# A change to a kernel

A Trainium2 kernel in raw Bass. Each change is traced through the code before it is run; then its result is given, and at the end why.

## The inputs

From the reference program:

~~~python
kernel_name = 'mk_conv_preact_d4_conv_nhwc16_r4_50ad56'
~~~

The reference program's inputs, by name, type and shape:

~~~text
x: float32 [4, 128, 128, 16]
L0_conv_h0: float32 [16, 16, 1, 1]
L0_conv_numerators: float32 [4, 16, 16, 8, 8]
L0_conv_denumerator: float32 [16, 16, 8, 8]
L1_conv_Wq: float32 [8, 8, 16, 4096]
L1_conv_bq: float32 [4096]
L1_conv_Wk: float32 [8, 8, 16, 4096]
L1_conv_bk: float32 [4096]
L1_conv_Wv: float32 [8, 8, 16, 4096]
L1_conv_bv: float32 [4096]
L1_conv_ln_scale: float32 [16]
L1_conv_ln_bias: float32 [16]
L1_conv_Wout: float32 [8, 8, 64, 1024]
L1_conv_bout: float32 [1024]
L2_conv_filters: float32 [3, 3, 16, 16]
L2_conv_bias: float32 [16]
L3_conv_h0: float32 [16, 16, 1, 1]
L3_conv_numerators: float32 [4, 16, 16, 8, 8]
L3_conv_denumerator: float32 [16, 16, 8, 8]
~~~

## The kernel

This version passes the check below. Parts that the changes do not touch are left out, as marked.

~~~python
from contextlib import ExitStack
import numpy as np
import concourse.bass as bass
from concourse import mybir
ALU = mybir.AluOpType
ACT = mybir.ActivationFunctionType
AX = mybir.AxisListType
F32 = mybir.dt.float32
def allocators(nc, ctx, prefix):
    sems = []
    def clear():
        nc.clear_and_free_semaphores(sems)
        nc.all_engine_barrier()
    ctx.callback(clear)
    def sb(name, shape, dt=F32):
        return ctx.enter_context(nc.sbuf_tensor(prefix + name, shape, dt))
    def ps(name, shape):
        return ctx.enter_context(nc.psum_tensor(prefix + name, shape, F32))
    def sem(name):
        sems.append(nc.alloc_semaphore(name=prefix + name))
        return sems[-1]
    return sb, ps, sem
L, FW, B, C = 128, 64, 4, 16
LAGS = 4
HALF = L // 2
# ... lines 26 to 65 left out
    for par in range(2):
# ... lines 67 to 75 left out
def patch_tables():
# ... lines 77 to 88 left out
    for n, m in enumerate((q, k)):
        for d in range(2):
            two[n, 0, 64 * d:64 * d + 64, d] = m
    pix, grp = np.arange(128) % 64, np.arange(128) % 16 // 2
# ... lines 93 to 99 stand in the diff
def split_high(eng, out, src):
    return eng.activation(out, src, ACT.Copy)
def split_low(eng, out, src, high):
    return eng.tensor_tensor(out, src, high.bitcast(F32), ALU.subtract)
# ... lines 104 to 106 left out
    return pe.matmul(out, w[1], x[0], start=False, stop=last)
def store_filters(eng, scratch, stage, stored, pair, jp, piece):
# ... lines 109 to 115 stand in the diff
    LAG_GROUPS = {1: range(0, 3), 2: range(3, 6), 3: range(6, 8)}
    SLOT_UNITS = {4: range(0, 3), 5: range(3, 6), 6: range(6, 9), 7: range(9, 12), 8: range(12, 16)}
    LAST = 3
    KB, PIECES = L // 8, 8
    with ExitStack() as ctx:
        sb, ps, sem = allocators(nc, ctx, "f_")
        taps_ab = sb("taps_ab", [65, UNITS, 2, PAIRS])
        taps_q = sb("taps_q", [65, 17, 128])
        taps_p = sb("taps_p", [128, 2, L])
# ... lines 125 to 131 stand in the diff
                                      for n in range(4))
# ... lines 133 to 139 stand in the diff
        h0s = early[0:65, 896:1408].rearrange("p (y i j) -> p y i j", y=2, i=C)
        h0_taps = early[0:65, 1408:1920].rearrange("p (u n) -> p u n", u=UNITS)
        ab = ps("ab", [128, 16, 2, 2, PAIRS])
        ring = [ps(f"ring{k}", [128, 512]) for k in range(4)]
        raw_in, consts_in, h0_in = sem("raw_in"), sem("consts_in"), sem("h0_in")
        taps_in, chunk_ready, rows_ready = sem("taps_in"), sem("chunk_ready"), sem("rows_ready")
        turned, turned_out, edges_set, taps_ready = sem("turned"), sem("turned_out"), sem("edges_set"), sem("taps_ready")
# ... lines 147 to 151 left out
        tables_in, stats_ready = sem("tables_in"), sem("stats_ready")
        image_in = [sem(f"image_in{b}") for b in range(B)]
        block = ctx.enter_context(nc.Block())
# ... lines 155 to 172 left out
        def _(sp):
            for layer in range(2):
                for ab_ in range(2):
                    src = io[("den", "num")[ab_] + str(layer)].rearrange("(t a) b p q -> t (a b) (p q)", t=2)
                    for t in range(2):
                        sp.dma_start(raw[:, layer * 4 + ab_ * 2 + t, :], src[t]).then_inc(raw_in, 16)
            sp.dma_start(ident, const["ident"]).then_inc(raw_in, 16)
            sp.dma_start(inv_h[:], const["inv_h"]).then_inc(consts_in, 16)
            sp.dma_start(respread_raw[:], const["respread"]).then_inc(consts_in, 16)
            for layer in range(2):
                h0 = io[f"h0{layer}"].rearrange("i j a b -> (a b) (i j)")
                sp.dma_start(h0s[:, layer], h0.broadcast_to([65, 256])).then_inc(h0_in, 16)
            sp.dma_start(taps_q[:], const["taps_q"].rearrange("k (b m) -> k b m", b=17)).then_inc(taps_in, 16)
            sp.dma_start(taps_p[:], const["taps_p"].rearrange("k (o n) -> k o n", o=2)).then_inc(taps_in, 16)
# ... lines 187 to 192 stand in the diff
                store_filters(sp, scratch, stage, stored, pair, jp, piece)
# ... lines 194 to 200 left out
            for piece in range(PIECES):
                store(UNITS // 2 - 1, 0, piece)
# ... lines 203 to 209 stand in the diff
            mm.then_inc(chunk_ready, 1)
        def second_axis(q, octet):
# ... lines 212 to 214 left out
            for part in range(2):
                if octet < SETS - 1:
                    for r in range(4):
                        mm = nc.tensor.matmul(ab[:, 4 * r:4 * r + 4, part], taps_p[32 * r:32 * r + 32, part],
                                              rows[32 * r:32 * r + 32, 4 * octet:4 * octet + 4], start=True, stop=True)
                else:
                    mm = nc.tensor.matmul(ab[:, 0, part], taps_p[0:32, part], rows[0:32, 16], start=True, stop=True)
# ... lines 222 to 400 left out
            def reciprocal(q, blk):
                if blk >= NB:
                    return
                n, f, s = q * NB + blk, width(blk), blk % DEEP
                dve.wait_ge(mag_ready, n + 1)
                nc.vector.reciprocal(rec[:, s, 0:f], mag[:, s, 0:f]).then_inc(rec_ready, 1)
# ... lines 407 to 468 left out
KB, RING, NEAR = L // 2 // LAGS, 4, 11
EVEN, ODD, SUM = range(3)
EARLY = 2
def filter_tensor(nc, name):
    return nc.sbuf_tensor(name, [128, RING, 3, C, 2, 4 * KB], F32)
def image_stats(nc, image, stats, b):
    for g in range(8):
# ... lines 476 to 482 stand in the diff
def sum_filters(eng, filt, k):
    even, odd, both = (filt[0:64, k, phase, :, :, 0:4 * NEAR] for phase in range(3))
    return eng.tensor_tensor(both, even, odd, ALU.add)
def filters_of(filt, k, phases, lower, column, first):
    some = filt[64 * lower:64 * lower + 64, k, phases, :, column, 0:4 * (NEAR if phases.start == SUM else KB)]
    if first:
        return some.rearrange("p h j (n s) -> p (h j) n s", s=4)[:, :, :, 1:4]
    return some.rearrange("p h j n -> p (h j) n")
# ... lines 491 to 497 stand in the diff
    POINTS, HALVES_DONE = 11, 6
    SPREAD = (0, 1, 2, 3, 5, 6, 7, 8)
    LAST_PAIR, FETCH_AT = 7, 5
    LAST_BATCH = RING * (N_BATCHES - 1)
# ... lines 502 to 507 stand in the diff
        if i % 3 == 2:
            ROW_ORDER.append((1, i // 3))
    ROW_ORDER += [(1, i) for i in range(C // 3, C)]
    LAST_EVEN = max(v for v, (par, i) in enumerate(ROW_ORDER) if par == 0)
    FIRST_LOAD_AT = LAST_EVEN + 3
# ... lines 513 to 519 stand in the diff
        dev = sb("dev", [128, 32, 2])
        spread = sb("spread", [128, 32, 2])
        mean = sb("mean", [128, 32])
# ... lines 523 to 528 stand in the diff
        rows = shifted[:, RING - 1]
        cols = spare[:].rearrange("p a r n -> p (a r n)").rearrange("p (i b h) -> p i b h", i=C, b=B)
        total = spare[:, 0].rearrange("p r n -> p (r n)").rearrange("p (k m t) -> p k m t", k=RING, t=HALF)
        out = spare[:, 1].rearrange("p r n -> p (r n)")[:, 0:RING * B * L].rearrange("p (k b t q) -> p k b t q", k=RING, b=B, q=2)
        prod = filt[:].rearrange("p k h j c n -> p (k h j c n)")[:, 0:2 * C * B * L].rearrange("p (o j n) -> p o j n", o=2, j=C)
        acc = [[ps(f"acc{k}{phase}", [128, 2 * B, HALF]) for phase in range(3)] for k in range(2)]
        direct = [ps(f"direct{k}", [128, B, L]) for k in range(2)]
        turn = [a[:].rearrange("p (b g) t -> p b (g t)", b=B) for a in (*acc[0], acc[1][2])]
        freq = [acc[1][k][:].rearrange("p (b g) t -> p b (g t)", b=B) for k in range(2)]
        tot = direct[1][:].rearrange("p b f -> p (b f)")[:, 0:64]
        img = [a[:].rearrange("p (j g) t -> p j (g t)", j=4) for a in (*acc[0], *acc[1])] + [a[:] for a in direct]
        zeroed = sem("zeroed")
        sum_ready, mean_ready, dev_ready, sq_ready = sem("sum_ready"), sem("mean_ready"), sem("dev_ready"), sem("sq_ready")
        spread_ready, var_ready, std_ready, rstd_ready = sem("spread_ready"), sem("var_ready"), sem("std_ready"), sem("rstd_ready")
# ... lines 543 to 547 left out
        filt_summed, rows_summed, turned, edge_set = (sem(n) for n in ("filt_summed", "rows_summed", "turned", "edge_set"))
        progress, odd_out, both_ready, parted, acc_out = (sem(n) for n in ("progress", "odd_out", "both_ready", "parted", "acc_out"))
# ... lines 550 to 556 stand in the diff
            return v > LAST_EVEN and v % 2 == 1
        def store_rows(eng, v, par, i, c):
            eng.dma_start(scratch["spectrum"][c, i, par * FW:(par + 1) * FW],
                          rows[FW * c:FW * (c + 1), v % 4].rearrange("p b q t -> p (b q t)")).then_inc(rows_stored[v % 4], 16)
        def load_rows(eng, g, k, s):
            at = scratch["spectrum"].rearrange("c i s n -> (c i) (s n)")[:, 4 * B * ROW * g + B * ROW * s:4 * B * ROW * g + B * ROW * (s + 1)]
            eng.dma_start(shifted[:, k, s].rearrange("p b q t -> p (b q t)")[:, 0:RUN],
                          bass.AP(tensor=at.tensor, offset=at.offset + 1, ap=[[L * B * ROW, 2 * C], [1, LAGS], [1, RUN]])).then_inc(rows_in[k], 16)
# ... lines 565 to 573 left out
        def _(sp):
# ... lines 575 to 617 left out
            for place, pieces in enumerate((range(0, 12), range(12, 24), range(24, 32))):
                for m in pieces:
                    sp.wait_ge(progress, POINTS * (LAST_BATCH + 1 + place) + max(0, m - pieces[0] - 1))
# ... lines 621 to 623 left out
            for c in range(2):
                at = slice(4 * (LAST_BATCH - GROUPS // 2), FW - 4)
                sp.dma_start(prod[FW * c + at.start:FW * c + at.stop, 1], scratch["products"][FW + at.start:FW + at.stop, :, c]).then_inc(late_in, 16)
            sp.wait_ge(acc_out, GROUPS)
# ... lines 628 to 633 stand in the diff
                if i >= 4:
                    pe.wait_ge(cols_ready, i - 3)
                for b in range(B):
                    mm = nc.tensor.transpose(turn[i % 4][:, b], image[:, b, :, i], ident[:])
                mm.then_inc(turn_ready, 1)
            nc.tensor.matmul(tot.rearrange("p (n s) -> p n s", s=2), average[:],
                             stats[:].rearrange("p n (s k) -> p n s k", k=3)[:, :, :, 1], start=True, stop=True).then_inc(sum_ready, 1)
# ... lines 641 to 676 left out
            def group(n, k):
# ... lines 678 to 691 left out
                if g:
                    pe.wait_ge(turned, 2 * g)
                pe.wait_ge(rows_summed, g + 1)
                product(k, SUM)
# ... lines 696 to 705 stand in the diff
            pe.wait_ge(inv_in, 16)
            pe.wait_ge(even_in, 16 * C)
            pe.wait_ge(acc_out, GROUPS - 1)
            for u in range(3):
                back(u, 0)
            pe.wait_ge(acc_out, GROUPS)
            for u in range(3, AHEAD):
                back(u, 0)
            pe.wait_ge(odd_in, 16 * C)
            pe.wait_ge(late_in, 16 * 2)
            pe.wait_ge(last_in, 16 * 8)
# ... lines 717 to 725 stand in the diff
                pool.wait_ge(filt_in[k], 64 * (n + 1))
                sum_filters(nc.gpsimd, filt, k).then_inc(filt_summed, 1)
            for k in range(EARLY):
                sum_of_filters(0, k)
            pool.wait_ge(freq_ready, 2 * C)
            for n in range(N_BATCHES):
                for k in range(RING):
                    if RING * n + k >= EARLY:
                        sum_of_filters(n, k)
# ... lines 735 to 740 stand in the diff
            dve.memset(rows[:, :, :, :, 0:LAGS].rearrange("p k b q t -> p (k b q) t"), 0.0).then_inc(zeroed, 1)
            nc.vector.memset(odd[:, :, :, 0:1], 0.0).then_inc(edge_set, 1)
            sample = stats[:].rearrange("p n (s k) -> p n s k", k=3)
            dve.wait_ge(sum_ready, 1)
            nc.vector.tensor_reduce(mean[:], tot.rearrange("p (n s) -> p n s", s=2), AX.X, ALU.add).then_inc(mean_ready, 1)
            dve.wait_ge(mean_ready, 1)
            nc.vector.tensor_tensor(dev[:], sample[:, :, :, 1], mean[:].unsqueeze(2).broadcast_to([128, 32, 2]),
                                    ALU.subtract).then_inc(dev_ready, 1)
# ... lines 749 to 780 left out
            def finish(n, k):
                dve.wait_ge(progress, POINTS * (RING * n + k + 1))
                dve.wait_ge(both_ready, RING * n + k + 1)
                nc.vector.tensor_tensor(out[:, k, :, :, 1], acc_of(k, SUM), both[:, k % 2], ALU.subtract).then_inc(parted, 1)
                late = out[:, k].rearrange("p b t q -> p b (t q)")[:, :, FAR_AT:]
                dve.wait_ge(parted, RING * n + k + 1)
                nc.vector.tensor_tensor(late, late, direct[k % 2][:, :, 0:FAR], ALU.add).then_inc(acc_out, 1)
            dve.wait_ge(edge_set, 1)
            for n in range(N_BATCHES):
# ... lines 790 to 799 stand in the diff
                stage, stored = staged
                for at in range(4, 8):
                    store_filters(act, scratch, stage, stored, LAST_PAIR, 1, at)
# ... lines 803 to 805 left out
            nc.scalar.activation(std[:], var[:], ACT.Sqrt, bias=eps[:, 0:1]).then_inc(std_ready, 1)
# ... lines 807 to 837 left out
            def store(n, k):
# ... lines 839 to 842 left out
            for g in range(GROUPS):
# ... lines 844 to 846 left out
                if g < GROUPS - 1:
                    store(*divmod(g, RING))
# ... lines 849 to 854 stand in the diff
                    act.dma_start(out_dram[b], image[:, b]).then_inc(out_stored, 16)
                act.wait_ge(out_stored, 16 * B)
PATCHES = 1024
N = 512
def slabs(w):
    return w.rearrange("r s c (d n) -> d (s c) r n", d=8)
def moments_tensors(sb, ps):
    return (sb("average", [128, 128]), sb("eps", [128, 1]), sb("stats", [128, B, 8, 6]), sb("dev", [128, B, 16]),
# ... lines 863 to 958 stand in the diff
    USED_AT = {v: n for n, v in enumerate(USE_ORDER)}
# ... lines 960 to 966 stand in the diff
        bias = [sb(f"bias_{n}", [128, 8, 4]) for n in "qkv"]
        scale_shift = sb("scale_shift", [128, 8, 2])
        bout = sb("bout", [128, 8])
        eps = sb("eps", [128, 1])
# ... lines 971 to 973 left out
        with nc.sbuf_tensor(tag + "spill", [128, SPILLED, N], F32) as spill:
# ... lines 975 to 978 left out
        bank = [ps(f"bank{k}", [128, N]) for k in range(8)]
# ... lines 980 to 984 left out
        xs = raw[:, 1]
# ... lines 986 to 994 left out
        added_up, mean_done, centred, squared, paired, squares_added, var_done, std_ready, inverted = (sem(n) for n in (
            "added_up", "mean_done", "centred", "squared", "paired", "squares_added", "var_done", "std_ready", "inverted"))
        v_done, spilled, normed_ready, affine_ready, used = (sem(n) for n in ("v_done", "spilled", "normed_ready", "affine_ready", "used"))
        out_in = [sem(f"out_in{k}") for k in range(2)]
        out_high, out_low, tile_done, acc_done, summed, stored, rest_in = (sem(n) for n in (
            "out_high", "out_low", "tile_done", "acc_done", "summed", "stored", "rest_in"))
        xs_in, scaled, x_high, x_low = sem("xs_in"), sem("scaled"), sem("x_high"), sem("x_low")
        block = ctx.enter_context(nc.Block())
        @block.sync
        def _(sp):
# ... lines 1005 to 1040 left out
            for half in range(2):
# ... lines 1042 to 1048 left out
                if half == 0:
                    for g in range(2):
                        sp.wait_ge(low[g], STEPS + 6)
# ... lines 1052 to 1057 stand in the diff
                    if half == 0 and j == 16:
                        sp.wait_ge(x_low, 2)
                        load_query_or_key(K, 1, 0)
                    if j == 31:
                        sp.wait_ge(out_low, 32 * half + 29)
                        sp.dma_start(rest_of_x, scratch["patches"][half]).then_inc(rest_in, 16)
# ... lines 1064 to 1068 left out
        def _(pe):
# ... lines 1070 to 1503 left out
def local_conv(nc, io, image, tables, scratch, const, tag):
    with ExitStack() as ctx:
        sb, ps, sem = allocators(nc, ctx, tag)
        xt = sb("xt", [128, 8, PATCHES])
# ... lines 1508 to 1514 stand in the diff
        edge = sb("edge", [96, B, 16, L])
        res = sb("res", [128, 3, 4, L])
        acc = [ps(f"acc{k}", [128, 4, L]) for k in range(3)]
        turn = [ps(f"turn{k}", [128, 4, 128]) for k in range(3)]
        zeroed, w_in, ident_in, bias_in = sem("zeroed"), sem("w_in"), sem("ident_in"), sem("bias_in")
        edge_in = [sem(f"edge_in{b}") for b in range(B)]
        acc_done, res_ready, turned, moved = sem("acc_done"), sem("res_ready"), sem("turned"), sem("moved")
        xt_in = [sem(f"xt_in{b}") for b in range(B)]
        average_in, stats_ready, step, sum_ready = sem("average_in"), sem("stats_ready"), sem("step"), sem("sum_ready")
        std_ready, normed, border = sem("std_ready"), sem("normed"), sem("border")
        tables_in, image_ready = sem("tables_in"), sem("image_ready")
        sample = stats[:].rearrange("p b r (s k) -> p b (r s) k", k=3)
        block = ctx.enter_context(nc.Block())
        @block.sync
        def _(sp):
            for b in range(B):
                sp.dma_start(xt[:, :, 256 * b:256 * b + 256], scratch["patches"][b // 2][:, :, 256 * (b % 2):256 * (b % 2) + 256]
                             ).then_inc(xt_in[b], 16)
            sp.dma_start(average[:], const["average_groups"]).then_inc(average_in, 16)
            sp.wait_ge(border, 2)
            for b in range(B):
                sp.wait_ge(normed, b + 1)
                for dy in range(3):
                    for side in range(2):
                        rows = padded[16 * 7:128] if side == 0 else padded[0:16]
                        sp.dma_start(edge[32 * dy + 16 * side:32 * dy + 16 * side + 16, b],
                                     rows[:, b, 2 * side:2 * side + 16, dy:dy + L]).then_inc(edge_in[b], 16)
            sp.dma_start(average_2[:], const["average"]).then_inc(tables_in, 16)
            sp.dma_start(fwd_w[:], const["fwd_w"]).then_inc(tables_in, 16)
            sp.wait_ge(tables_in, 32)
        @block.gpsimd
        def _(pool):
            pool.memset(band[:], 0.0)
            pool.memset(cross[:], 0.0).then_inc(zeroed, 1)
            pool.memset(padded[:, :, 0:18:17, :], 0.0).then_inc(border, 1)
            pool.wait_ge(border, 1)
            pool.memset(padded[:, :, :, 0:L + 2:L + 1], 0.0).then_inc(border, 1)
        @block.scalar
        def _(act):
            act.wait_ge(zeroed, 1)
            for s in range(8):
                for dx in range(3):
                    at = s + dx - 1
                    if 0 <= at < 8:
                        act.dma_start(band[C * at:C * at + C, :, C * s:C * s + C],
                                      io["filters3"][:, dx].rearrange("y i j -> i y j")).then_inc(w_in, 16)
            for dy in range(3):
                act.dma_start(cross[32 * dy:32 * dy + 16, 0:C], io["filters3"][dy, 0]).then_inc(w_in, 16)
                act.dma_start(cross[32 * dy + 16:32 * dy + 32, 7 * C:8 * C], io["filters3"][dy, 2]).then_inc(w_in, 16)
            act.dma_start(ident[:], const["ident"]).then_inc(ident_in, 16)
            for s in range(8):
                act.dma_start(bias[C * s:C * s + C, :], io["bias3"].rearrange("(c o) -> c o", o=1)).then_inc(bias_in, 16)
            act.wait_ge(step, 6)
            nc.scalar.activation(std[:], var[:], ACT.Sqrt, bias=eps[:, 0:1]).then_inc(std_ready, 1)
            for t in range(16):
                b, w4 = t // 4, t % 4
                act.wait_ge(turned, t + 1)
                nc.scalar.activation(image[:, b, 32 * w4:32 * w4 + 32, :].rearrange("h w c -> h (w c)"),
                                     turn[t % 3][:].rearrange("h a n -> h (a n)"), ACT.Copy).then_inc(moved, 1)
        @block.tensor
        def _(pe):
            pe.wait_ge(average_in, 16)
            pe.wait_ge(stats_ready, 8 * B)
            nc.tensor.matmul(tot[:], average[:], sample[:, :, :, 1], start=True, stop=True).then_inc(sum_ready, 1)
            pe.wait_ge(step, 5)
            nc.tensor.matmul(tot[:], average[:], spread[:], start=True, stop=True).then_inc(sum_ready, 1)
            pe.wait_ge(border, 2)
            pe.wait_ge(w_in, 16 * 28)
            pe.wait_ge(ident_in, 16)
            def turn_tile(t):
                pe.wait_ge(res_ready, t + 1)
                if t >= 3:
                    pe.wait_ge(moved, t - 2)
                for k in range(4):
                    mm = nc.tensor.transpose(turn[t % 3][:, k], res[:, t % 3, k], ident[:])
                mm.then_inc(turned, 1)
            for t in range(16):
                b, w4 = t // 4, t % 4
                if t >= 3:
                    pe.wait_ge(res_ready, t - 2)
                pe.wait_ge(normed, b + 1)
                for dy in range(3):
                    nc.tensor.matmul(acc[t % 3][:], band[:, dy], padded[:, b, 4 * w4 + 1:4 * w4 + 5, dy:dy + L],
                                     start=dy == 0, stop=False)
                if w4 == 0:
                    pe.wait_ge(edge_in[b], 16 * 6)
                nc.tensor.matmul(acc[t % 3][:], cross[:], edge[:, b, 4 * w4:4 * w4 + 4], start=False, stop=True).then_inc(acc_done, 1)
                if t >= 1:
                    turn_tile(t - 1)
            turn_tile(15)
        @block.vector
        def _(dve):
# ... lines 1607 to 1645 left out
            dve.wait_ge(image_ready, B)
def build(nc, io, const, out):
    scratch = {
        "filters": nc.dram_tensor("filters_dram", (GROUPS, 128, 8, 2, 256), F32, kind="Internal").ap(),
        "spectrum": nc.dram_tensor("spectrum_dram", (2, C, L, B * ROW), F32, kind="Internal").ap(),
        "products": nc.dram_tensor("products_dram", (L, C, 2, B * L), F32, kind="Internal").ap(),
# ... lines 1652 to 1671 stand in the diff
        tables = tables_tensors(sb)
# ... lines 1673 to 1679 stand in the diff
    "L1_conv_ln_scale": "ln_scale", "L1_conv_ln_bias": "ln_bias", "L1_conv_Wout": "Wout", "L1_conv_bout": "bout",
# ... lines 1681 to 1683 left out
def kernel(**inputs):
# ... lines 1685 to 1689 left out
    arrays, io, const = {}, {}, {}
    for name, short in INPUTS.items():
        a = _np.ascontiguousarray(inputs[name])
        arrays[f"in_{name}"] = a
        io[short] = nc.dram_tensor(f"in_{name}", a.shape, _mybir.dt.from_np(a.dtype), kind="ExternalInput").ap()
    for layer in range(2):
# ... lines 1696 to 1699 left out
        const[name] = nc.dram_tensor(f"const_{name}", a.shape, _mybir.dt.float32, kind="ExternalInput").ap()
    out = nc.dram_tensor("out_dram", (4, 128, 128, 16), _mybir.dt.float32, kind="ExternalOutput").ap()
# ... lines 1702 to 1704 left out
~~~

## The check

Each version is built for the chip and then run in the instruction-level simulator with its race detector on. The run must end, and the outputs must be finite and agree with the reference within bounds. A version can fail by a data race, a semaphore race, a deadlock, NaN or inf, wrong values, a read of memory that it has not written, or a refusal by the build. The simulator fills memory that was never written with NaN and refuses most reads of bytes that still belong to an earlier tile.

## Change 1, to the kernel above

~~~diff
--- before.py
+++ after.py
@@ -93,7 +93,7 @@
     return {
         "patch_q": two[0, 0].reshape(128, 256), "patch_k": two[1, 0].reshape(128, 256), "patch_back": back,
         "over_dims": (pix[:, None] == pix) / 16.0, "average_groups": (grp[:, None] == grp) / 256.0,
-        "average": np.full((128, 128), 1 / 256), "ident": np.eye(128),
+        "average": np.full((128, 128), 1 / 256), "ident": np.eye(128), "groups": grp[:, None] == np.arange(8),
     }
 R32 = mybir.dt.float32r
 GROUPS = L // 4
@@ -109,7 +109,7 @@
     n = GROUPS // 8
     return eng.dma_start(scratch["filters"][n * piece:n * piece + n, :, pair, jp].rearrange("g p n -> p g n"),
                          stage[:, jp, n * piece:n * piece + n].rearrange("p g m k s -> p g (m k s)")).then_inc(stored[jp], 16)
-def build_filters(nc, io, image, spare, tables, stage, stored, scratch, const):
+def build_filters(nc, io, image, spare, tables, stage, lags, stored, scratch, const):
     UNITS, PAIRS = 16, 32
     NB, SETS, CHUNKS, DEEP = 9, 5, 4, 3
     CHUNK_AT = {4: 0, 5: 1, 6: 2, 8: 3}
@@ -125,7 +125,7 @@
         rows = sb("rows", [128, 17, 2, PAIRS])
         inv_h = sb("inv_h", [L, 3, L])
         respread = sb("respread", [L, 2, 2 * 128], R32)
-        ident_0, average, fwd_w, stats = tables
+        ident_0, average, fwd_w, stats, groups = tables
         held = image[:].rearrange("p b w c -> p (b w c)")
         size = DEEP * 8 * PAIRS
         den, sq, straight, crossed = (held[:, 2 * size * n:2 * size * (n + 1)].rearrange("p (s f t n) -> p s f t n", s=DEEP, f=8, t=2)
@@ -133,7 +133,6 @@
         mag, rec = (held[:, size * n:size * (n + 1)].rearrange("p (s f n) -> p s f n", s=DEEP, f=8) for n in range(8, 10))
         nyq = sb("nyq", [128, 2, PAIRS])
         spec = spare[:].rearrange("p a r n -> p (a r n)").rearrange("p (k c n f) -> p k c n f", k=2, c=2, n=PAIRS)
-        lags = sb("lags", [128, 2, 2, L // LAGS, C, LAGS], R32)
         early = stage[:].rearrange("p j g m k s -> p (j g m k s)")
         raw = early[:, 0:512].rearrange("p (t n) -> p t n", t=8)
         ident, respread_raw = early[:, 512:640], early[:, 640:896]
@@ -187,6 +186,7 @@
             sp.dma_start(ident_0[:], const["ident"]).then_inc(tables_in, 16)
             sp.dma_start(average[:], const["average"]).then_inc(tables_in, 16)
             sp.dma_start(fwd_w[:], const["fwd_w"]).then_inc(tables_in, 16)
+            sp.dma_start(groups[:], const["groups"]).then_inc(tables_in, 16)
             def store(pair, jp, piece):
                 if piece == 0:
                     sp.wait_ge(far_out, KB * (2 * pair + jp + 1))
@@ -203,7 +203,7 @@
             sp.wait_ge(spec_ready, UNITS)
             for b in range(B):
                 sp.dma_start(image[:, b], io["x"][b]).then_inc(image_in[b], 16)
-            sp.wait_ge(tables_in, 48)
+            sp.wait_ge(tables_in, 64)
         def first_axis(q, c, bank):
             for m, b in enumerate(blocks_of(c)):
                 mm = nc.tensor.matmul(chunk(bank)[:, m], taps_q[:, b], taps_ab[:, q], start=True, stop=True)
@@ -476,7 +476,7 @@
         op = nc.vector.bn_stats(stats[:, 8 * b + g], image[:, b, :, 2 * g:2 * g + 2])
     return op
 def tables_tensors(sb):
-    return sb("ident", [128, 128]), sb("average", [128, 128]), sb("fwd_w", [L, 2, 128]), sb("stats", [128, 32, 6])
+    return sb("ident", [128, 128]), sb("average", [128, 128]), sb("fwd_w", [L, 2, 128]), sb("stats", [128, 32, 6]), sb("groups", [128, 8])
 def load_filters(eng, filt, scratch, layer, g, k, q):
     return eng.dma_start(filt[0:64, k, EVEN:SUM, 4 * q:4 * q + 4].rearrange("p h j c n -> p h (j c n)"),
                          scratch["filters"][g:g + 1, :, 4 * layer + q].rearrange("o (h p) j n -> p (o h) (j n)", h=2))
@@ -491,7 +491,7 @@
 def lower_columns(eng, filt, k, phases, column, first):
     return eng.activation(filters_of(filt, k, phases, 1, column, first), filters_of(filt, k, phases, 0, 1 - column, first), ACT.Copy,
                           scale=1.0 if column else -1.0)
-def filtered_layer(nc, layer, image, tables, staged, spare, filt, scratch, const, out_dram, tag):
+def filtered_layer(nc, io, layer, image, tables, staged, patches, spare, filt, scratch, const, out_dram, tag):
     N_BATCHES = GROUPS // RING
     RUN = B * ROW - LAGS
     FAR_AT, FAR = 2 * LAGS * NEAR, L - 2 * LAGS * NEAR
@@ -502,6 +502,7 @@
     QUARTERS = 4
     UNITS = [(quarter, b) for b in range(B) for quarter in range(QUARTERS)]
     AHEAD = 8
+    PATCH_TILES = {8: (0, 1), 9: (2, 3), 10: (4, 5), 12: (6, 7), 14: (8, 9), 15: (10, 11)}
     ROW_ORDER = []
     for i in range(C):
         ROW_ORDER.append((0, i))
@@ -513,7 +514,7 @@
     TURN_AT = {19: (slice(EVEN, SUM), 0), 22: (slice(EVEN, SUM), 1), 25: (slice(SUM, 3), 0), 28: (slice(SUM, 3), 1)}
     with ExitStack() as ctx:
         sb, ps, sem = allocators(nc, ctx, tag)
-        ident, average, fwd_w, stats = tables
+        ident, average, fwd_w, stats, groups = tables
         inv_w = sb("inv_w", [128, 2, L])
         eps = sb("eps", [128, 1])
         warm = sb("warm", [128, 1])
@@ -523,6 +524,8 @@
         var = sb("var", [128, 32])
         std = sb("std", [128, 32])
         rstd = sb("rstd", [128, 32])
+        with nc.sbuf_tensor(tag + "xt", [128, 8, PATCHES], F32) as xt:
+            pass
         shifted = sb("shifted", [128, RING, 4, B, 2, HALF + LAGS])
         odd = sb("odd", [128, 2, B, 1 + HALF])
         both = sb("both", [128, 2, B, HALF])
@@ -550,7 +553,25 @@
         prod_stored = [sem(f"prod_stored{k}") for k in range(RING)]
         inv_in, even_in, odd_in, late_in, last_in = sem("inv_in"), sem("even_in"), sem("odd_in"), sem("late_in"), sem("last_in")
         done, added, out_stored = sem("done"), sem("added"), sem("out_stored")
+        image_ready, sums_done, means_done, centred, squared, paired, vars_done, roots_done, selected = (sem(n) for n in (
+            "image_ready", "sums_done", "means_done", "centred", "squared", "paired", "vars_done", "roots_done", "selected"))
+        inverted, moments_ready = sem("inverted"), sem("moments_ready")
+        slab_in = [sem(f"slab_in{k}") for k in range(2)]
+        w_high, w_low, tiles, moved, scaled, x_high, x_low = (sem(n) for n in (
+            "w_high", "w_low", "tiles", "moved", "scaled", "x_high", "x_low"))
+        if patches is not None:
+            x, w, norm_mean, norm_rstd, patches_stored = patches
+            bank = [*acc[0], *acc[1], *direct]
+            turn_bank = [bank[(0, 1)[t % 2] if t < 14 else t - 8] for t in range(16)]
+            turn_tile = [a[:].rearrange("p a t -> p (a t)").rearrange("p (k n) -> p k n", k=4) for a in turn_bank]
+            norm_tot = acc[0][2][:].rearrange("p a t -> p (a t)")[:, 0:32]
+            sample_of = [stats[:, 16 * half:16 * half + 16].rearrange("p n (s k) -> p n s k", k=3) for half in range(2)]
+            chosen = sb("chosen", [128, 2, 8])
         block = ctx.enter_context(nc.Block())
+        def place(u):
+            if patches is None or u < 8:
+                return u % 8
+            return 3 + (u - 8) % 5
         def acc_of(k, phase):
             return acc[k % 2][phase][:, 0:B]
         def shared(v):
@@ -628,6 +649,14 @@
             for freq_at in range(2):
                 for c in range(2):
                     move_products(sp, GROUPS - 1, freq_at, c)
+            if patches is not None:
+                sp.dma_start(spare[:, 0], slabs(io["Wq"])[0]).then_inc(slab_in[0], 16)
+                sp.wait_ge(last_in, 16 * 8)
+                sp.dma_start(spare[:, 1], slabs(io["Wk"])[0]).then_inc(slab_in[1], 16)
+                for b in range(B):
+                    sp.wait_ge(moved, 4 * b + 4)
+                    sp.dma_start(scratch["patches"][b // 2][:, :, 256 * (b % 2):256 * (b % 2) + 256],
+                                 xt[:, :, 256 * b:256 * b + 256]).then_inc(patches_stored[b], 16)
         @block.tensor
         def _(pe):
             def turn_channel(i):
@@ -696,10 +725,26 @@
             for n in range(N_BATCHES):
                 for k in range(RING):
                     group(n, k)
+            def turn_patches(t):
+                if t % 4 == 0:
+                    pe.wait_ge(added, t + 4)
+                if 2 <= t < 14:
+                    pe.wait_ge(moved, t - 1)
+                for k in range(4):
+                    b, ww = (4 * t + k) // 16, (4 * t + k) % 16
+                    mm = nc.tensor.transpose(turn_tile[t][:, k], image[:, b, 8 * ww:8 * ww + 8, :].rearrange("h s c -> h (s c)"), ident[:])
+                mm.then_inc(tiles, 1)
+            def total_means(half):
+                pe.wait_ge(image_ready, 8 * half + 8)
+                nc.tensor.matmul(norm_tot.rearrange("p (n s) -> p n s", s=2), average[:], sample_of[half][:, :, :, 1],
+                                 start=True, stop=True).then_inc(sums_done, 1)
+            def total_spreads(half):
+                pe.wait_ge(paired, half + 1)
+                nc.tensor.matmul(norm_tot, average[:], spread[:, 0:16].rearrange("p n s -> p (n s)"), start=True, stop=True).then_inc(sums_done, 1)
             def back(u, par):
                 quarter, b = UNITS[u]
                 for j in range(4):
-                    mm = nc.tensor.matmul(img[u % 8][:, j], prod[:, par, 4 * quarter + j, L * b:L * b + L], inv_w[:, par],
+                    mm = nc.tensor.matmul(img[place(u)][:, j], prod[:, par, 4 * quarter + j, L * b:L * b + L], inv_w[:, par],
                                           start=par == 0 and j == 0, stop=par == 1 and j == 3)
                 if par == 1:
                     mm.then_inc(done, 1)
@@ -717,9 +762,21 @@
             for u in range(AHEAD):
                 back(u, 1)
             for u in range(AHEAD, len(UNITS)):
-                pe.wait_ge(added, u - AHEAD + 1)
+                pe.wait_ge(added, u - AHEAD + 1 if patches is None else u - 4)
                 back(u, 0)
                 back(u, 1)
+                if patches is not None:
+                    for t in PATCH_TILES.get(u, ()):
+                        turn_patches(t)
+                    if u == 11:
+                        total_means(0)
+                    if u == 13:
+                        total_spreads(0)
+            if patches is not None:
+                for t in range(12, 16):
+                    turn_patches(t)
+                total_means(1)
+                total_spreads(1)
         @block.gpsimd
         def _(pool):
             def sum_of_filters(n, k):
@@ -735,6 +792,10 @@
                     pool.wait_ge(rows_in[k], 64 * (n + 1))
                     at = shifted[:, k].rearrange("p s b q t -> p (s b) q t")
                     nc.gpsimd.tensor_tensor(total[:, k], at[:, :, 0, 0:HALF], at[:, :, 1, 0:HALF], ALU.add).then_inc(rows_summed, 1)
+            if patches is not None:
+                for k in range(2):
+                    pool.wait_ge(w_high, k + 1)
+                    split_low(nc.gpsimd, w[k][:, 1], heads_of(spare[:, k], 0), w[k][:, 0]).then_inc(w_low, 1)
         @block.vector
         def _(dve):
             dve.memset(eps[:], 1e-5)
@@ -790,10 +851,56 @@
                 for k in range(RING):
                     drain(n, k)
                     finish(n, k)
+            def centre_groups(half):
+                dve.wait_ge(sums_done, 2 * half + 1)
+                nc.vector.tensor_reduce(mean[:, 0:16], norm_tot.rearrange("p (n s) -> p n s", s=2), AX.X, ALU.add).then_inc(means_done, 1)
+                dve.wait_ge(means_done, half + 1)
+                nc.vector.tensor_tensor(dev[:, 0:16], sample_of[half][:, :, :, 1], mean[:, 0:16].unsqueeze(2).broadcast_to([128, 16, 2]),
+                                        ALU.subtract).then_inc(centred, 1)
+                dve.wait_ge(centred, half + 1)
+                nc.vector.tensor_tensor(dev[:, 0:16], dev[:, 0:16], dev[:, 0:16], ALU.mult).then_inc(squared, 1)
+                dve.wait_ge(squared, half + 1)
+                nc.vector.scalar_tensor_tensor(out=spread[:, 0:16], in0=sample_of[half][:, :, :, 2], scalar=1.0 / 128, in1=dev[:, 0:16],
+                                               op0=ALU.mult, op1=ALU.add).then_inc(paired, 1)
+                pick_groups(norm_mean[:, 2 * half:2 * half + 2], mean[:, 0:16], 2 * half)
+            def pick_groups(out, values, n):
+                nc.vector.tensor_tensor(chosen[:], values.rearrange("p (b g) -> p b g", b=2),
+                                        groups[:].unsqueeze(1).broadcast_to([128, 2, 8]), ALU.mult).then_inc(selected, 1)
+                dve.wait_ge(selected, n + 1)
+                return nc.vector.tensor_reduce(out, chosen[:], AX.X, ALU.add)
+            def select_groups(half):
+                dve.wait_ge(sums_done, 2 * half + 2)
+                nc.vector.tensor_reduce(var[:, 0:16], norm_tot.rearrange("p (n s) -> p n s", s=2), AX.X, ALU.add).then_inc(vars_done, 1)
+                dve.wait_ge(roots_done, half + 1)
+                nc.vector.reciprocal(rstd[:, 0:16], std[:, 0:16]).then_inc(inverted, 1)
+                dve.wait_ge(inverted, half + 1)
+                pick_groups(norm_rstd[:, 2 * half:2 * half + 2], rstd[:, 0:16], 2 * half + 1).then_inc(moments_ready, 1)
+                dve.wait_ge(moments_ready, half + 1)
             for u, (quarter, b) in enumerate(UNITS):
                 dve.wait_ge(done, u + 1)
                 at = image[:, b, :, 4 * quarter:4 * quarter + 4]
-                nc.vector.tensor_tensor(at, at, img[u % 8].rearrange("p j w -> p w j"), ALU.add).then_inc(added, 1)
+                nc.vector.tensor_tensor(at, at, img[place(u)].rearrange("p j w -> p w j"), ALU.add).then_inc(added, 1)
+                if patches is not None:
+                    dve.wait_ge(added, u + 1)
+                    for g in range(2 * quarter, 2 * quarter + 2):
+                        op = nc.vector.bn_stats(stats[:, 8 * b + g], image[:, b, :, 2 * g:2 * g + 2])
+                    op.then_inc(image_ready, 1)
+                    if u == 11:
+                        centre_groups(0)
+                    if u == 13:
+                        select_groups(0)
+            if patches is not None:
+                centre_groups(1)
+                for b in range(2):
+                    at = slice(256 * b, 256 * b + 256)
+                    dve.wait_ge(patches_stored[b], 16)
+                    nc.vector.tensor_scalar(xt[:, :, at], xt[:, :, at], norm_mean[:, b:b + 1], norm_rstd[:, b:b + 1],
+                                            ALU.subtract, ALU.mult).then_inc(scaled, 1)
+                select_groups(1)
+                for b in range(2):
+                    at = slice(256 * b, 256 * b + 256)
+                    dve.wait_ge(x_high, b + 1)
+                    split_low(nc.vector, x[:, 1, :, at], xt[:, :, at], x[:, 0, :, at]).then_inc(x_low, 1)
         @block.scalar
         def _(act):
             if staged is not None:
@@ -849,6 +956,34 @@
             act.wait_ge(acc_out, GROUPS)
             for m in range(4, 8):
                 move_products(act, GROUPS - 1, m // 2, m % 2)
+            def move_tile(t):
+                act.wait_ge(tiles, t + 1)
+                nc.scalar.activation(xt[:, :, 64 * t:64 * t + 64], turn_tile[t].rearrange("p k (h r) -> p r (k h)", r=8),
+                                     ACT.Copy).then_inc(moved, 1)
+            def split_slab(k):
+                act.wait_ge(slab_in[k], 16)
+                split_high(nc.scalar, w[k][:, 0], heads_of(spare[:, k], 0)).then_inc(w_high, 1)
+            def take_root(half):
+                act.wait_ge(vars_done, half + 1)
+                nc.scalar.activation(std[:, 0:16], var[:, 0:16], ACT.Sqrt, bias=eps[:, 0:1]).then_inc(roots_done, 1)
+            if patches is not None:
+                split_slab(0)
+                for t in range(6):
+                    move_tile(t)
+                split_slab(1)
+                for t in range(6, 8):
+                    move_tile(t)
+                take_root(0)
+                for t in range(8, 12):
+                    move_tile(t)
+                act.wait_ge(tiles, 16)
+                for b in range(2):
+                    at = slice(256 * b, 256 * b + 256)
+                    act.wait_ge(scaled, b + 1)
+                    split_high(nc.scalar, x[:, 0, :, at], xt[:, :, at]).then_inc(x_high, 1)
+                take_root(1)
+                for t in range(12, 16):
+                    move_tile(t)
             if out_dram is not None:
                 for b in range(B):
                     act.wait_ge(added, QUARTERS * (b + 1))
@@ -863,96 +998,7 @@
             sb("spread", [128, B, 16]), sb("var", [128, B]), sb("std", [128, B]), ps("tot", [128, B, 16]))
 def heads_of(slab, g):
     return slab.rearrange("p r (e h) -> p r h e", h=4)[:, :, 2 * g:2 * g + 2, :]
-def to_patches(nc, io, image, mean, rstd, raw, x, w, scratch, const, tag):
-    with ExitStack() as ctx:
-        sb, ps, sem = allocators(nc, ctx, tag)
-        ident = sb("ident", [128, 128])
-        xt = sb("xt", [128, 8, PATCHES])
-        average, eps, stats, dev, spread, var, std, tot = moments_tensors(sb, ps)
-        turn = [ps(f"turn{k}", [128, 4, L]) for k in range(4)]
-        ident_in, average_in, turned, moved, stored = (sem(n) for n in ("ident_in", "average_in", "turned", "moved", "stored"))
-        xs = sb("xs", [128, 8, N])
-        next_in = [sem(f"next_in{k}") for k in range(2)]
-        w_high, w_low, scaled, x_high, x_low = (sem(n) for n in ("w_high", "w_low", "scaled", "x_high", "x_low"))
-        stats_ready, step, sum_ready, std_ready = sem("stats_ready"), sem("step"), sem("sum_ready"), sem("std_ready")
-        sample = stats[:].rearrange("p b r (s k) -> p b (r s) k", k=3)
-        block = ctx.enter_context(nc.Block())
-        @block.sync
-        def _(sp):
-            sp.dma_start(ident[:], const["ident"]).then_inc(ident_in, 16)
-            sp.dma_start(average[:], const["average_groups"]).then_inc(average_in, 16)
-            for k, name in enumerate(("Wq", "Wk")):
-                sp.dma_start(raw[:, k], slabs(io[name])[0]).then_inc(next_in[k], 16)
-            for half in range(2):
-                sp.wait_ge(moved, 8 * half + 8)
-                sp.dma_start(scratch["patches"][half], xt[:, :, N * half:N * half + N]).then_inc(stored, 16)
-            sp.wait_ge(stored, 32)
-        @block.tensor
-        def _(pe):
-            pe.wait_ge(ident_in, 16)
-            for t in range(16):
-                if t >= 4:
-                    pe.wait_ge(moved, t - 3)
-                for k in range(4):
-                    b, ww = (4 * t + k) // 16, (4 * t + k) % 16
-                    mm = nc.tensor.transpose(turn[t % 4][:, k], image[:, b, 8 * ww:8 * ww + 8, :].rearrange("h s c -> h (s c)"),
-                                             ident[:])
-                mm.then_inc(turned, 1)
-            pe.wait_ge(average_in, 16)
-            pe.wait_ge(stats_ready, 8 * B)
-            nc.tensor.matmul(tot[:], average[:], sample[:, :, :, 1], start=True, stop=True).then_inc(sum_ready, 1)
-            pe.wait_ge(step, 5)
-            nc.tensor.matmul(tot[:], average[:], spread[:], start=True, stop=True).then_inc(sum_ready, 1)
-        @block.scalar
-        def _(act):
-            for t in range(16):
-                act.wait_ge(turned, t + 1)
-                nc.scalar.activation(xt[:, :, 64 * t:64 * t + 64], turn[t % 4][:].rearrange("p k (h r) -> p r (k h)", r=8),
-                                     ACT.Copy).then_inc(moved, 1)
-            for k in range(2):
-                act.wait_ge(next_in[k], 16)
-                split_high(nc.scalar, w[k][:, 0], heads_of(raw[:, k], 0)).then_inc(w_high, 1)
-            act.wait_ge(step, 6)
-            nc.scalar.activation(std[:], var[:], ACT.Sqrt, bias=eps[:, 0:1]).then_inc(std_ready, 1)
-            for b in range(2):
-                act.wait_ge(scaled, b + 1)
-                split_high(nc.scalar, x[:, 0, :, 256 * b:256 * b + 256], xs[:, :, 256 * b:256 * b + 256]).then_inc(x_high, 1)
-        @block.gpsimd
-        def _(pool):
-            for k in range(2):
-                pool.wait_ge(w_high, k + 1)
-                split_low(nc.gpsimd, w[k][:, 1], heads_of(raw[:, k], 0), w[k][:, 0]).then_inc(w_low, 1)
-        @block.vector
-        def _(dve):
-            dve.memset(eps[:], 1e-5).then_inc(step, 1)
-            for b in range(B):
-                dve.wait_ge(moved, 4 * b + 4)
-                for r in range(8):
-                    nc.vector.bn_stats(stats[:, b, r], xt[:, r, 256 * b:256 * b + 256]).then_inc(stats_ready, 1)
-            dve.wait_ge(sum_ready, 1)
-            nc.vector.tensor_reduce(mean[:], tot[:], AX.X, ALU.add).then_inc(step, 1)
-            dve.wait_ge(step, 2)
-            nc.vector.tensor_tensor(dev[:], sample[:, :, :, 1], mean[:].unsqueeze(2).broadcast_to([128, B, 16]),
-                                    ALU.subtract).then_inc(step, 1)
-            dve.wait_ge(step, 3)
-            nc.vector.tensor_tensor(dev[:], dev[:], dev[:], ALU.mult).then_inc(step, 1)
-            dve.wait_ge(step, 4)
-            nc.vector.scalar_tensor_tensor(out=spread[:], in0=sample[:, :, :, 2], scalar=1.0 / 128, in1=dev[:],
-                                           op0=ALU.mult, op1=ALU.add).then_inc(step, 1)
-            dve.wait_ge(sum_ready, 2)
-            nc.vector.tensor_reduce(var[:], tot[:], AX.X, ALU.add).then_inc(step, 1)
-            dve.wait_ge(std_ready, 1)
-            nc.vector.reciprocal(rstd[:], std[:]).then_inc(step, 1)
-            dve.wait_ge(step, 7)
-            for b in range(2):
-                at = slice(256 * b, 256 * b + 256)
-                nc.vector.tensor_scalar(xs[:, :, at], xt[:, :, at], mean[:, b:b + 1], rstd[:, b:b + 1],
-                                        ALU.subtract, ALU.mult).then_inc(scaled, 1)
-            for b in range(2):
-                at = slice(256 * b, 256 * b + 256)
-                dve.wait_ge(x_high, b + 1)
-                split_low(nc.vector, x[:, 1, :, at], xs[:, :, at], x[:, 0, :, at]).then_inc(x_low, 1)
-def patch_mixer(nc, io, x, w, mean, rstd, raw, scratch, const, tag):
+def patch_mixer(nc, io, x, w, store, mean, rstd, raw, patches_stored, scratch, const, tag):
     STEPS, SPLITS, SLABS, SPILLED, RING = 16, 24, 12, 8, 3
     BANK_OF_ROW, LAST_ROWS = (3, 4, 5, 6, 7, 2, 0, 1), (6, 7, 5, 0, 1, 2, 3, 4)
     USE_ORDER = [8, 9, 10, 11] + [v for n in range(8) for v in (n, 12 + n)] + list(range(20, 32))
@@ -960,7 +1006,6 @@
     Q, K = 0, 1
     with ExitStack() as ctx:
         sb, ps, sem = allocators(nc, ctx, tag)
-        store = sb("store", [128, 4, 8, N])
         with nc.sbuf_tensor(tag + "sums", [128, 4, N], F32) as sums:
             pass
         u_out = sb("u_out", [128, 2, 2, N], R32)
@@ -1052,6 +1097,8 @@
                     load_query_or_key(Q, 1, 0)
                     for g in range(2):
                         sp.wait_ge(low[g], STEPS + 7)
+                    for b in range(2, 4):
+                        sp.wait_ge(patches_stored[b], 16)
                     sp.dma_start(xs, scratch["patches"][1]).then_inc(xs_in, 16)
                 for j in range(2, 32):
                     load_out(half, j)
@@ -1508,7 +1555,7 @@
         padded = sb("padded", [128, B, 18, L + 2])
         average, eps, stats, dev, spread, var, std, tot = moments_tensors(sb, ps)
         mean, rstd = sb("mean", [128, B]), sb("rstd", [128, B])
-        ident, average_2, fwd_w, stats_2 = tables
+        ident, average_2, fwd_w, stats_2, groups = tables
         band = sb("band", [128, 3, 128])
         cross = sb("cross", [96, 128])
         bias = sb("bias", [128, 1])
@@ -1652,20 +1699,28 @@
         "patches": nc.dram_tensor("patches_dram", (2, 128, 8, N), F32, kind="Internal").ap(),
     }
     with nc.sbuf_tensor("mean1", [128, B], F32) as mean, nc.sbuf_tensor("rstd1", [128, B], F32) as rstd:
-        with nc.sbuf_tensor("raw_weights", [128, 2, 8, 512], F32) as raw:
-            with ExitStack() as ctx:
-                sb, ps, sem = allocators(nc, ctx, "a_")
-                image = sb("image0", [128, B, L, C])
+        with ExitStack() as ctx:
+            sb, ps, sem = allocators(nc, ctx, "p_")
+            patches_stored = [sem(f"patches_stored{b}") for b in range(B)]
+            raw = sb("raw_weights", [128, 2, 8, 512])
+            with nc.sbuf_tensor("image0", [128, B, L, C], F32) as image:
+                pass
+            x = sb("xn", [128, 2, 8, N], R32)
+            with nc.sbuf_tensor("stage", [128, 2, GROUPS, 4, L // 8, 4], F32) as stage:
+                pass
+            with filter_tensor(nc, "filt0") as filt:
+                pass
+            store = sb("store", [128, 4, 8, N])
+            with nc.sbuf_tensor("lags", [128, 2, 2, L // LAGS, C, LAGS], R32) as lags:
+                pass
+            w = [sb(f"w{k}", [128, 2, 8, 2, 128], R32) for k in range(2)]
+            with ExitStack() as inner:
+                sb, ps, sem = allocators(nc, inner, "a_")
                 tables = tables_tensors(sb)
                 stored = [sem(f"stored{k}") for k in range(2)]
-                with nc.sbuf_tensor("stage", [128, 2, GROUPS, 4, L // 8, 4], F32) as stage:
-                    build_filters(nc, io, image, raw, tables, stage, stored, scratch, const)
-                with filter_tensor(nc, "filt0") as filt:
-                    filtered_layer(nc, 0, image, tables, (stage, stored), raw, filt, scratch, const, None, "c0_")
-            with nc.sbuf_tensor("xn", [128, 2, 8, N], R32) as x:
-                with nc.sbuf_tensor("w0", [128, 2, 8, 2, 128], R32) as w0, nc.sbuf_tensor("w1", [128, 2, 8, 2, 128], R32) as w1:
-                    to_patches(nc, io, image, mean, rstd, raw, x, (w0, w1), scratch, const, "tp_")
-                    patch_mixer(nc, io, x, (w0, w1), mean, rstd, raw, scratch, const, "m_")
+                build_filters(nc, io, image, raw, tables, stage, lags, stored, scratch, const)
+                filtered_layer(nc, io, 0, image, tables, (stage, stored), (x, w, mean, rstd, patches_stored), raw, filt, scratch, const, None, "c0_")
+            patch_mixer(nc, io, x, w, store, mean, rstd, raw, patches_stored, scratch, const, "m_")
     with ExitStack() as ctx:
         sb, ps, sem = allocators(nc, ctx, "e_")
         image = sb("image1", [128, B, L, C])
@@ -1673,7 +1728,7 @@
         local_conv(nc, io, image, tables, scratch, const, "l_")
         with filter_tensor(nc, "filt1") as filt:
             with nc.sbuf_tensor("spare", [128, 2, 8, 512], F32) as spare:
-                filtered_layer(nc, 1, image, tables, None, spare, filt, scratch, const, out, "c3_")
+                filtered_layer(nc, io, 1, image, tables, None, None, spare, filt, scratch, const, out, "c3_")
 INPUTS = {
     "x": "x", "L0_conv_h0": "h00", "L0_conv_numerators": "num0", "L0_conv_denumerator": "den0",
     "L1_conv_Wq": "Wq", "L1_conv_bq": "bq", "L1_conv_Wk": "Wk", "L1_conv_bk": "bk", "L1_conv_Wv": "Wv", "L1_conv_bv": "bv",
~~~

### Trace

1. Hunks in order.
- Tables gain `groups`, [128, 8], with one more load on `tables_in`; that wait goes from 48 to 64.
- `lags` becomes a parameter of `build_filters`.
- `filtered_layer` gains `io` and `patches`, with `PATCH_TILES`, an `xt` allocated and freed just before `shifted`, new semaphores, `chosen`, bank views and `place(u)`.
- SP gains two slab loads and four `patches_stored` DMAs. PE gains transposes and moment matmuls. Pool gains low splits. DVE gains statistics, scaling and low splits. ACT gains tile moves, roots and high splits.
- `to_patches` goes. `patch_mixer` takes `store` from outside and waits on `patches_stored[2..3]`.
- `build` overlays x on `image0`, and `store` plus `w` on `filt0`.

2. Tables. `groups` is a bool array, while `np.eye` and `np.full` are float64 and the DRAM tensors are float32; the converting lines are left out, but the other tables already need a cast. Four loads of 16 give 64. `local_conv` unpacks five names and reads no `groups`. Closed.

3. SBUF overlay. `stage` is 2·32·4·16·4·4 B = 64 KiB, `lags` 32 KiB, `filt0` 4·3·16·2·64·4 B = 96 KiB, `store` 64 KiB, and `w` 2·16 KiB. With stack placement from S, `filt0` covers S..S+96K, `stage` and `store` S..S+64K, `lags` and `w` S+64K..S+96K. `prod` is 64 KiB of `filt`, so `w` does not touch it. ACT writes `w` only after its own `act.wait_ge(acc_out, GROUPS)`, when the filter products are over. Closed.

4. Does x overwrite the image too early? Both are 32 KiB. ACT first writes x after `act.wait_ge(tiles, 16)`, so all transposes have read the image. The DVE statistics precede `scaled`, which ACT also awaits. Closed.

5. Banks of `back`. For u = 8 to 15, `place` gives 3, 4, 5, 6, 7, 3, 4, 5. At u=8 bank 3 was used by u=3, and the wait is `added` 4. At u=12 bank 7 was used by u=7, wait 8. At u=13 bank 3 was used by u=8, wait 9. Transposes 0 to 13 alternate banks 0 and 1; tile t waits `moved` t-1, so tile t-2 has left. Tiles 14 and 15 use banks 6 and 7, last used by u=11 and u=12, and tile 12 waited `added` 16. `norm_tot` is bank 2; `image_ready` 8 implies unit 2 was drained. Closed.

6. Deadlock check, half 0. PE at u=11 finishes `back`, then `total_means(0)` needs `image_ready` 8, reached after DVE unit 7. DVE at u=11 needs `done` 12 and then `sums_done` 1; both come from PE before it goes on. `total_spreads(0)` after `back(13)` needs `paired` 1 from DVE's u=11. DVE at u=13 needs `roots_done` 1; ACT reaches `take_root(0)` after tile 7, which PE transposed at u=12. Tile 9 needs `moved` 8, already met before that root. Closed.

7. Deadlock check, half 1. Tile 13 needs `moved` 12, supplied by ACT's tiles 8 to 11 before the `tiles` 16 wait. DVE runs `centre_groups(1)` with `sums_done` 3, waits `patches_stored[0]` and `[1]` (SP needs `moved` 4 and 8), and scales. ACT splits, and takes root 1 after `vars_done` 2. DVE then sees `x_high` 1 and 2, already posted. ACT finishes with tiles 12 to 15, and SP stores b=2 and b=3. No cycle.

8. Moments. `bn_stats` covers 2·128 values in two halves of 128, so 1/128 fits. `average` is 1/256, and the reduce over two gives the mean per (b, channel pair). `groups` selects p % 16 // 2, matching the (s c) partitions of `xt`. `selected` runs 1, 2, 3, 4 against waits n+1. `var`, `std` and `spread` are rewritten only after `roots_done`, `inverted` and `sums_done` waits. `norm_mean` of half 0 is followed by later DVE work and its `moments_ready` wait on the FIFO engine. Closed.

9. Slabs. `spare[:, 0]` held `total`, whose reads end before SP's `acc_out` wait. `spare[:, 1]` held `out`; SP waits `last_in` 128 before overwriting it. Earlier `out` stores wait in lines left out. No fault appears in the printed part.

10. `xt` over `shifted`: 32 KiB against 34 KiB, first written after ACT's `acc_out` wait. Inside the layer this closes. In-place scaling of `xt` for b=0 and 1 waits each `patches_stored` first. Closed.

11. Who waits for stores b=2 and b=3 to finish reading `xt` before its bytes are reused? SP's last statement is the loop ending in `.then_inc(patches_stored[b], 16)`; it waits for none of them. DVE waits only for b in `range(2)`. The removed `to_patches` ended with `sp.wait_ge(stored, 32)`; its replacement sits deep in the mixer, after `sp.wait_ge(low[g], STEPS + 7)`, and guards the reading of `scratch["patches"][1]`. The block exit and `clear()` bring engines together, but the Trainium skill makes a DMA's data certain only through its full completion count, not by its issuer moving on.

12. Do mixer tensors land on those bytes? `inner` is closed before `patch_mixer`, so mixer allocation restarts where `tables` began, base 0. Tables: 512 + 512 + 1024 + 768 + 32 = 2848 B. Then `inv_w` 1024, `eps` and `warm` (8 B, or 64 padded), `dev` and `spread` 512, and four [128, 32] tensors 512. `xt` thus starts near 4904 to 4960. Row r=0 for b=3 starts 3072 B further and runs about 7976..9000 or 8032..9056.
In the mixer, `sums` is freed, `u_out` takes 0..8192, and the three `bias` tensors, `scale_shift`, `bout` and `eps` take roughly 8192..8700. All six small tensors lie inside b=3's row 0, and the end of `u_out` meets b=2 as well.

13. Are they written early? Their filling lines are left out, so the exact engine is unknown. However, the only printed wait on `patches_stored[3]` stands behind `low` at STEPS + 7, while layer setup such as `eps` and biases would normally come near the start. Store b=3 is issued only after `moved` 16, the last ACT work of the layer, and moves 1 MiB. A mixer write at byte 8192 and up has no printed edge to that read.

14. Weighing. Counts, banks, deadlock and arithmetic close. The open point is the outstanding reads of `xt` for b=2 and b=3, crossing into a function that reuses the same bytes for its biases and `eps`. The remaining doubt is the hidden fill lines and what the block's end does with DMAs. The likeliest outcome is a data race between that DMA read and the mixer's early writes.

Verdict before the run: it fails with a data race (chance of passing: 36 in 100).

### Result

The version failed with a data race.

~~~text
RaceCondition: Single-core race (core 0)
WRITE(m_eps) without proper synchronization with prior op READ(c0_xt) that updates p_patches_stored3 to 16, but this WRITE only waited on p_patches_stored3 >= 0. The prior op is SDMA packets on HWDGE queue of SP (qSPDynamicHW) engines 0,1,2,3,4,5,6,7,8,9,10,11,12,13,14,15 (#497 on engine 0).
Prior Instruction I-10517 :  SP DMACopy wait:S[c0_moved]>=16 out=[dt.float32@patches_dram_set+524544:[[512, 1024], [1, 1], [1, 256]]] in=[dt.float32@c0_xt_set+768:[[8192, 128], [1024, 8], [1, 256]]] queue=qSPDynamicHW mode=Copy oob_is_err=True cce_op=AluOpType.bypass single_packet=False ant_dge_precooked=False  update:S[p_patches_stored3]+=16
Current Instruction I-26979 : DVE Memset out=[dt.float32@m_eps_set:[[1, 128], [1, 1]]] mode=Const constant=897988541  update:S[m_eps_set]++1
~~~

## Trying a fix

Step 11 found it, with steps 12 and 13: `c0_xt` offset 768 is b=3, still read when DVE's memset writes `m_eps`. The write has `p_patches_stored3` at 0, not 16. SP must wait for b=2 and b=3 before the layer's block ends.

~~~diff
--- before.py
+++ after.py
@@ -658,4 +658,6 @@
                     sp.dma_start(scratch["patches"][b // 2][:, :, 256 * (b % 2):256 * (b % 2) + 256],
                                  xt[:, :, 256 * b:256 * b + 256]).then_inc(patches_stored[b], 16)
+                for b in range(2, B):
+                    sp.wait_ge(patches_stored[b], 16)
         @block.tensor
         def _(pe):
~~~

SP cannot reach the end of the layer's block before both outstanding stores reach 16, so every mixer write to the old `xt` bytes follows them through the barrier. `patches_stored[0]` and `[1]` are already awaited by DVE. Both DMAs are issued before the new waits, so no deadlock arises, and no space is added. The mixer's own waits stay and are met at once. The remaining risk is a second fault in the mixer that this race hid. Chance of passing: 88 in 100.

The patched version passed the check.

The pass shows that the check meets no other fault once the stores of b=2 and b=3 are both awaited. The message names only b=3; the b=2 wait was not tested alone, and the patched version was not run on a chip. It cures the fault, and gives up the overlap of both stores with the mixer's start, which leaves the waits in `patch_mixer` redundant. Allocating `xt` so that every later write to its bytes, on any engine, is ordered after those waits would also do.

## Why change 1 failed

The rule comes from the Trainium skill's DMA page: only the full 16 shows that a DMA's data has landed, so here SP leaving its block after issuing one has not ended the DMA's reads. Before the change, `sp.wait_ge(stored, 32)` closed `to_patches` and covered both stores before their bytes were released. A chip can be harmed too, since a mixer value could enter the stored patches (not run).

The trace in hindsight. The verdict was right. Steps 11 to 13 decided it, and they hold: SP waits for neither of the last two stores, the mixer reuses the bytes, and an early setup write reaches them.

By the printed shapes, without padding, `xt` starts at 4904, and row 0 of b=3 covers 7976 to 9000. `eps` lies at 8672 to 8676, inside it. `u_out`, 0 to 8192, covers row 0 of b=2 (6952 to 7976) whole and the first part of b=3's; the message does not name that overlap, and the patched version waits for b=2 as well.

Steps 13 and 14 left open when `eps` is filled and what the block's end does with DMAs. The failing run settled both: the memset had no wait on that store, and the block's end did not order the DMA before it. The patched version's pass shows that waits on SP before that end suffice.

To carry over. When a stage's closing wait on its DMA stores is moved into a later stage, check that every buffer those DMAs read stays allocated until that wait, on all engines. If its bytes are reused earlier, order every write to them, on any engine, after the full completion count, for example by a wait before the buffer is released or by one before those writes.
